# Attention output accumulation: one PSUM bank per block, hi and lo value products summed in PSUM, normalisation moved from GpSimd to VectorE

A Trainium2 kernel in raw Bass, reviewed for correctness before it was run.

## The reference

~~~python
import numpy as np
import jax
import jax.numpy as jnp
def _softmax(x, axis=-1):
    return jax.nn.softmax(x, axis=axis)
def _gelu(x):
    return jax.nn.gelu(x, approximate=True)
def _silu(x):
    return jax.nn.silu(x)
def _sigmoid(x):
    return jax.nn.sigmoid(x)
def _layernorm(x, axis=-1, eps=1e-05):
    m = jnp.mean(x, axis=axis, keepdims=True)
    v = jnp.var(x, axis=axis, keepdims=True)
    return (x - m) / jnp.sqrt(v + eps)
def _scatter_add(tgt, idx, src, axis=0):
    return tgt.at[idx].add(src)
def _segment_sum(src, seg, n):
    return jax.ops.segment_sum(src, seg, n)
kernel_name = 'mk_seq_postln_d1_jaxref_r4_418f78'
def setup_inputs(seed: int=0):
    np.random.seed(seed)
    _w = jnp.asarray
    def _L0_attn_setup():
        import jax, jax.numpy as jnp
        import numpy as np
        D_HEAD = 64
        MASK_FILL = -1000000.0
        key = jax.random.key(seed)
        ks = jax.random.split(key, 5)
        batch, seq, d_model, n_heads, d_head = (4, 512, 256, 16, D_HEAD)
        bound_qkv = float(np.sqrt(6.0 / (d_model + n_heads * d_head)))
        bound_out = float(np.sqrt(6.0 / (d_head + n_heads * d_model)))
        return {'resid': jax.random.normal(ks[0], (batch, seq, d_model), dtype=jnp.float32), 'W_Q': jax.random.uniform(ks[1], (d_model, n_heads, d_head), jnp.float32, -bound_qkv, bound_qkv), 'W_K': jax.random.uniform(ks[2], (d_model, n_heads, d_head), jnp.float32, -bound_qkv, bound_qkv), 'W_V': jax.random.uniform(ks[3], (d_model, n_heads, d_head), jnp.float32, -bound_qkv, bound_qkv), 'W_out': jax.random.uniform(ks[4], (d_head, n_heads, d_model), jnp.float32, -bound_out, bound_out), 'b_out': jnp.zeros((d_model,), dtype=jnp.float32)}
    _L0_attn_in = _L0_attn_setup()
    def _L0_ffn_setup():
        import jax, jax.numpy as jnp
        import numpy as np
        B, S, H, F, G = (8, 512, 256, 1024, 128)
        EPS = 1e-05
        def _dequant(q, scales, g):
            K, N = q.shape
            w = (q.astype(jnp.float32) - 128.0).reshape(K // g, g, N) * scales[:, None, :]
            return w.reshape(K, N)
        key = jax.random.key(seed)
        ks = jax.random.split(key, 8)
        x = jax.random.normal(ks[0], (B, S, H), dtype=jnp.float32)
        ln_gamma = jnp.ones((H,), jnp.float32)
        ln_beta = jnp.zeros((H,), jnp.float32)
        fc1_q = jax.random.randint(ks[1], (H, F), 0, 64, dtype=jnp.int32)
        fc2_q = jax.random.randint(ks[2], (F, H), 0, 64, dtype=jnp.int32)
        fc1_scales = jax.random.uniform(ks[3], (H // G, F), jnp.float32) * 0.02 + 0.001
        fc2_scales = jax.random.uniform(ks[4], (F // G, H), jnp.float32) * 0.02 + 0.001
        fc1_bias = jax.random.normal(ks[5], (F,), jnp.float32) * 0.02
        fc2_bias = jax.random.normal(ks[6], (H,), jnp.float32) * 0.02
        return {'x': x, 'ln_gamma': ln_gamma, 'ln_beta': ln_beta, 'fc1_q': fc1_q, 'fc1_scales': fc1_scales, 'fc1_bias': fc1_bias, 'fc2_q': fc2_q, 'fc2_scales': fc2_scales, 'fc2_bias': fc2_bias}
    _L0_ffn_in = _L0_ffn_setup()
    _d = {'L0_attn_resid': _L0_attn_in['resid'], 'L0_attn_W_Q': _L0_attn_in['W_Q'], 'L0_attn_W_K': _L0_attn_in['W_K'], 'L0_attn_W_V': _L0_attn_in['W_V'], 'L0_attn_W_out': _L0_attn_in['W_out'], 'L0_attn_b_out': _L0_attn_in['b_out'], 'L0_ffn_ln_gamma': _L0_ffn_in['ln_gamma'], 'L0_ffn_ln_beta': _L0_ffn_in['ln_beta'], 'L0_ffn_fc1_q': _L0_ffn_in['fc1_q'], 'L0_ffn_fc1_scales': _L0_ffn_in['fc1_scales'], 'L0_ffn_fc1_bias': _L0_ffn_in['fc1_bias'], 'L0_ffn_fc2_q': _L0_ffn_in['fc2_q'], 'L0_ffn_fc2_scales': _L0_ffn_in['fc2_scales'], 'L0_ffn_fc2_bias': _L0_ffn_in['fc2_bias']}
    _x0 = _d['L0_attn_resid']
    _d['L0_attn_resid'] = jax.random.normal(jax.random.fold_in(jax.random.key(seed), 1), (2, 2048, 256), dtype=_x0.dtype)
    del _x0
    return _d
def reference(L0_attn_resid, L0_attn_W_Q, L0_attn_W_K, L0_attn_W_V, L0_attn_W_out, L0_attn_b_out, L0_ffn_ln_gamma, L0_ffn_ln_beta, L0_ffn_fc1_q, L0_ffn_fc1_scales, L0_ffn_fc1_bias, L0_ffn_fc2_q, L0_ffn_fc2_scales, L0_ffn_fc2_bias):
    def _L0_attn_ref(resid, W_Q, W_K, W_V, W_out, b_out):
        import jax, jax.numpy as jnp
        import numpy as np
        D_HEAD = 64
        MASK_FILL = -1000000.0
        seq = resid.shape[1]
        d_head = W_Q.shape[-1]
        q = jnp.einsum('bsd,dhk->bshk', resid, W_Q)
        k = jnp.einsum('bsd,dhk->bshk', resid, W_K)
        v = jnp.einsum('bsd,dhk->bshk', resid, W_V)
        scores = jnp.einsum('bqhk,bkhd->bhqd', q, k.astype(q.dtype)) if False else jnp.einsum('bqhc,bshc->bhqs', q, k)
        scores = scores / jnp.sqrt(jnp.asarray(d_head, dtype=scores.dtype))
        causal_mask = jnp.triu(jnp.ones((seq, seq), dtype=bool), k=1)
        scores = jnp.where(causal_mask, MASK_FILL, scores)
        probs = jax.nn.softmax(scores, axis=-1)
        z = jnp.einsum('bhqs,bshc->bqhc', probs, v)
        out = jnp.einsum('bqhc,chd->bqd', z, W_out) + b_out
        return out
    def _L0_ffn_ref(x, ln_gamma, ln_beta, fc1_q, fc1_scales, fc1_bias, fc2_q, fc2_scales, fc2_bias):
        import jax, jax.numpy as jnp
        import numpy as np
        B, S, H, F, G = (8, 512, 256, 1024, 128)
        EPS = 1e-05
        def _dequant(q, scales, g):
            K, N = q.shape
            w = (q.astype(jnp.float32) - 128.0).reshape(K // g, g, N) * scales[:, None, :]
            return w.reshape(K, N)
        residual = x
        mu = jnp.mean(x, axis=-1, keepdims=True)
        var = jnp.mean(jnp.square(x - mu), axis=-1, keepdims=True)
        h = (x - mu) * jax.lax.rsqrt(var + EPS) * ln_gamma + ln_beta
        hf = h.reshape(-1, H)
        w1 = _dequant(fc1_q, fc1_scales, G)
        y = hf @ w1 + fc1_bias
        y = jax.nn.silu(y)
        w2 = _dequant(fc2_q, fc2_scales, G)
        z = y @ w2 + fc2_bias
        return residual + 0.5 * z.reshape(residual.shape)
    x = L0_attn_resid
    x = _layernorm(x + _L0_attn_ref(x, L0_attn_W_Q, L0_attn_W_K, L0_attn_W_V, L0_attn_W_out, L0_attn_b_out), axis=-1)
    x = _layernorm(x + _L0_ffn_ref(x, L0_ffn_ln_gamma, L0_ffn_ln_beta, L0_ffn_fc1_q, L0_ffn_fc1_scales, L0_ffn_fc1_bias, L0_ffn_fc2_q, L0_ffn_fc2_scales, L0_ffn_fc2_bias), axis=-1)
    return x
_drawn_inputs = setup_inputs
def setup_inputs(seed=0):
    import zlib
    import numpy as np
    out = dict(_drawn_inputs(seed))
    spreads = {'L0_attn_b_out': (0.0, 0.8), 'L0_ffn_ln_gamma': (1.0, 0.2), 'L0_ffn_ln_beta': (0.0, 0.1)}
    factors = {'L0_attn_W_Q': 5.286,
     'L0_attn_W_K': 6.896,
     'L0_attn_W_V': 3.309,
     'L0_attn_W_out': 3.902,
     'L0_ffn_fc1_bias': 50.369,
     'L0_ffn_fc2_bias': 200.0}
    for name, (base, spread) in spreads.items():
        noise = np.random.default_rng([zlib.crc32(name.encode()), seed]).standard_normal(out[name].shape)
        drawn = base * np.exp(spread * noise) if base else spread * noise
        out[name] = jnp.asarray(drawn.astype(out[name].dtype))
    for name, factor in factors.items():
        out[name] = (out[name] * factor).astype(out[name].dtype)
    return out
~~~

## The kernel before

This version passed the check below.

Parts that the change does not touch are left out, as marked.

~~~python
from contextlib import ExitStack
import concourse.bass as bass
from concourse import mybir
F32 = mybir.dt.float32
F32R = mybir.dt.float32r
BF16 = mybir.dt.bfloat16
F16 = mybir.dt.float16
I32 = mybir.dt.int32
ALU = mybir.AluOpType
ACT = mybir.ActivationFunctionType
AX = mybir.AxisListType
P = 128
B, S, D = 2, 2048, 256
H, C = 16, 64
F, G = 1024, 128
DT = D // P
FT = F // P
PAIRS = H // 2
UNITS = B * PAIRS
ST = S // P
QB = 512
NQ = S // QB
NBLK = 2 * NQ
TPB = QB // P
VW = 2 * C + 1
VS = VW + 1
START = 1
LAG = 3
NP = 5
NEG = -1.0e30
TINY = 2.0 ** -60
EXPONENT = 0x7F800000
EPS = 1e-5
SCALE = C ** -0.5
SCORE = 16.0
SHIFT = 5.545177444479562 * SCORE
TOKB = B * NQ
def block_of(n):
    return n % 2, n // 2
SLOTS = [(n, s) for n in range(NBLK) for s in range(2 * (block_of(n)[1] + 1))]
SLOT0 = [min(i for i, (m, _) in enumerate(SLOTS) if m == n) for n in range(NBLK)]
SLOTN = [max(i for i, (m, _) in enumerate(SLOTS) if m == n) for n in range(NBLK)]
NSLOT = len(SLOTS)
def chunks_of(n):
    q = block_of(n)[1]
    return [("chunk", n, t, c) for c in range(q + 1) for t in range(TPB)]
def chunk_width(n, t, c):
    return QB if c < block_of(n)[1] else P * (t + 1)
def slot_tiles(n, s):
    first = TPB * block_of(n)[1]
    keys = (2 * s, 2 * s + 1) if 2 * s < first else (first, first + 3) if 2 * s == first else (first + 1, first + 2)
    return [(i, k, max(0, k - first)) for i, k in enumerate(keys)]
def slot_cols(n, s):
    (_, _, f), (_, _, g) = slot_tiles(n, s)
    return slice(P * f, 2 * QB - P * g)
def tile_col(u, f, t):
    return P * t if u == 0 else QB + P * (t - f)
def last_slot_tile(n, t):
    return max((n, s, i) for m, s in SLOTS if m == n for i, _, f in slot_tiles(n, s) if f <= t)
GROUP_LIST = [("q", 0), ("q", 1), ("q", 2), ("k", 0), ("k", 1), ("k", 2), ("q", 3), ("k", 3)]
GROUPS = len(GROUP_LIST)
EARLY, LATE = {27: 0, 29: 1, 31: 2, 34: 3, 36: 4, 38: 5}, {0: 6, 1: 7}
V_STEPS = [7, 11, 16, 19]
FIRST_MAXIMA, TAIL_MAXIMA = {37: 3, 38: 3, 39: 3}, [2, 2, 1]
AHEAD_SLOTS, TAIL_SCORES = 2, [0, 1, 3]
DVE_SHARE = 0.80
AHEAD_BLOCKS = 2
MAXES = 4
RINGS = 3
LANES = 3
FIRST_W = 2
PEAKS = 1 + 3 * PAIRS + 1
X_PEAK = [0, PEAKS - 1]
W_STEPS = {12: 2, 16: 3, 20: 4, 24: 5, 28: 6, 32: 7}
X_PEAK_STEPS = [4, 8, 12, 16]
X_SPLIT_STEPS = [4, 10, 14, 22]
def step_base(i):
    pe = 0.43 * sum(TPB - f for _, _, f in slot_tiles(*SLOTS[i])) / TPB
    dve = 0.0
    if i >= LAG:
        pe += 0.112 * sum(TPB - f for _, _, f in slot_tiles(*SLOTS[i - LAG]))
        if i - LAG in SLOTN:
            dve += 0.9
    groups = (i in EARLY) + (i in LATE)
    pe, dve = pe + 1.3 * groups, dve + 1.4 * groups
    pe, dve = pe + 0.2 * FIRST_MAXIMA.get(i, 0), dve + 0.6 * FIRST_MAXIMA.get(i, 0)
    if i in V_STEPS:
        pe, dve = pe + 1.4, dve + 1.4
    return pe, dve
def chunk_cost(x):
    return 0.08 + 0.00105 * chunk_width(*x[1:])
def first_maxima():
    chunks, turns = chunks_of(0) + chunks_of(1) + chunks_of(2), []
    order = []
    for x in chunks:
        order.append(x)
        if turns and order[-3] == chunks_of(turns[0])[-1]:
            order.append(("turn", turns.pop(0)))
        if x == chunks_of(x[1])[-1]:
            turns.append(x[1])
    return order[:sum(FIRST_MAXIMA.values()) + sum(TAIL_MAXIMA)]
def spread_chunks():
    steps = [[] for _ in SLOTS]
    waiting = [x for n in range(NBLK) for x in chunks_of(n) if x not in first_maxima()]
    credit = 0.0
    time = [step_base(i)[0] for i in range(NSLOT)]
    for i in range(NSLOT):
        need = max([sum(chunk_cost(x) for x in waiting if x[1] <= n) * time[i] / sum(time[i:SLOT0[n] - 2])
                    for n in range(1, NBLK) if SLOT0[n] - 2 > i] + [0.0])
        credit = min(credit, 0.3) + DVE_SHARE * time[i] - step_base(i)[1]
        done = 0.0
        while waiting and waiting[0][1] <= SLOTS[i][0] + AHEAD_BLOCKS:
            cost = chunk_cost(waiting[0])
            if done + cost / 2 > max(need, credit):
# ... lines 115 to 125 left out
SPREAD = spread_chunks()
# ... lines 127 to 194 left out
ORDER = first_order() + [x for m in range(UNITS) for x in pair_order(m)]
def places(kinds):
    counted = [x for x in ORDER if x[0] in kinds]
    return {x: r for r, x in enumerate(counted)}
RING_AT = places(("chunk", "turn", "values", "group", "peaks", "scales"))
LANE_AT = places(("scores", "out"))
def peaks_before(at):
    seen = ORDER[:ORDER.index(at)]
    return sum((x[0] in ("w_peak", "x_peak")) + (x[0] == "x_peak" and x[3] == NQ - 1) for x in seen)
def lane_place(what, m, i, u=0):
    return LANE_AT[(what, m, i, u) if what == "scores" else (what, m, i)]
def attention(nc, shared, early_in, xT, wqkv, zT_dram, wout):
    with ExitStack() as ctx:
        def sb(name, shape, dt=F32):
            return ctx.enter_context(nc.sbuf_tensor(name, shape, dt))
        def sem(name):
            return ctx.enter_context(nc.semaphore(name))
# ... lines 212 to 217 left out
        qa = sb("qa", [P, 2, S], F16)
        qb = sb("qb", [P, 2, S], F16)
        ka = sb("ka", [P, 2, S], F16)
        kb = sb("kb", [P, 2, S], F16)
        x_raw = shared[0][:, :].rearrange("p (u d t) -> p u d t", u=NQ, d=DT)
        x_hi = sb("x_hi", [P, B, DT, S], F16)
        x_lo = sb("x_lo", [P, B, DT, S], F16)
        w_raw_first = shared[1][:, 0:FIRST_W * DT * 3 * P].rearrange("p (g d n) -> p g d n", g=FIRST_W, d=DT)
        w_raw_rest = sb("w_raw_rest", [P, PAIRS - FIRST_W, DT, 3 * P])
        w_hi = sb("w_hi", [P, PAIRS, DT, 3 * P], F16)
        w_lo = sb("w_lo", [P, PAIRS, DT, 3 * P], F16)
        v = sb("v", [P, 2, ST, 2, VS], F16)
        p_full = sb("p_full", [P, NP, 2 * QB])
        p_hi = sb("p_hi", [P, NP, 2 * QB], F16)
        p_lo = sb("p_lo", [P, NP, 2 * QB], F16)
        row_max = sb("row_max", [P, MAXES, TPB, NQ])
        neg_max = sb("neg_max", [P, 2, TPB])
        z_rcp = sb("z_rcp", [P, TPB])
        z_sum = sb("z_sum", [P, TPB, C])
        z_pair = sb("z_pair", [P, ST, 2, C])
        z_T = sb("z_T", [P, NQ, QB])
        x_peak = sb("x_peak", [P, NQ])
        peak = sb("peak", [P, PEAKS])
        top = sb("top", [PEAKS, 1])
        top_diag = sb("top_diag", [PEAKS, PEAKS])
        bound = sb("bound", [P, PEAKS])
        power = sb("power", [P, PEAKS], I32)
        scale = sb("scale", [P, PEAKS], I32)
        qk_power = sb("qk_power", [P, PAIRS])
        q_scale = sb("q_scale", [P, B, PAIRS])
        z_scale = sb("z_scale", [P, B, PAIRS])
        psum = ctx.enter_context(nc.psum_tensor("psum", [P, 8, QB], F32))
        LANE, RING, Z = 0, LANES, LANES + RINGS
        passed = sem("passed")
        consts = sem("consts")
        shift_rows = sem("shift_rows")
        x_loaded, w_loaded = [sem(f"x_loaded{u}") for u in range(NQ)], [sem("w_loaded0"), sem("w_loaded1")]
        peaked, topped, scaled = sem("peaked"), sem("topped"), sem("scaled")
        x_hi_done, x_split = sem("x_hi_done"), sem("x_split")
        w_hi_done, w_split = sem("w_hi_done"), sem("w_split")
        hi_ready = sem("hi_ready")
        copied = [sem("copied0"), sem("copied1")]
        v_hi_ready, v_ready = sem("v_hi_ready"), sem("v_ready")
        lane_ready, lane_read = sem("lane_ready"), sem("lane_read")
        ring_ready, ring_read = sem("ring_ready"), sem("ring_read")
        neg_ready = sem("neg_ready")
        probs_split = sem("probs_split")
        slot_used = sem("slot_used")
        z_read = sem("z_read")
        z_done = sem("z_done")
        z_stored = sem("z_stored")
        block = ctx.enter_context(nc.Block())
        SHIFT_ROWS = 6
        CONSTS = 13
        def reach(eng, semaphore, value):
            if value > 0:
                eng.wait_ge(semaphore, value)
        def w_raw(p):
            return w_raw_first[:, p, :, :] if p < FIRST_W else w_raw_rest[:, p - FIRST_W, :, :]
        def lane_bank(a):
            return psum[:, LANE + a % LANES, :]
        @block.sync
        def _(sp):
            def load_w(p0, p1):
                dst = w_raw_rest if p0 else w_raw_first
                sp.dma_start(dst[:, :, :, :], wqkv[p0:p1, :, :, :].rearrange("g p d n -> p g d n")
                             ).then_inc(w_loaded[int(p0 > 0)], 16)
            def load_x(b, u):
                if b:
                    sp.wait_ge(x_split, NQ)
                sp.dma_start(x_raw[:, u, :, :],
                             xT[b:b + 1, :, :, QB * u:QB * u + QB].rearrange("b p d s -> (b p) d s")).then_inc(x_loaded[u], 16)
            def copy_group(m, g):
                kind, u = GROUP_LIST[g]
                cols = slice(QB * u, QB * u + QB)
                at = m * GROUPS + g
                reach(sp, copied[at % 2], 32 * (at // 2))
                for h in range(2):
                    sp.sem_inc(passed, 1)
                    sp.wait_ge(hi_ready, at * 2 + h + 1)
                    sp.sem_inc(passed, 1)
                    src, other = slice(C * h, C * h + C), slice(C - C * h, 2 * C - C * h)
                    a = (qa if kind == "q" else ka)[src, h, cols]
                    dst = qb[src, h, cols] if kind == "q" else ka[other, h, cols]
                    sp.dma_start(dst, a).then_inc(copied[at % 2], 16)
            def store(m):
                if m == UNITS - 1:
# ... lines 305 to 307 left out
                    sp.dma_start(shared[1][:, :].rearrange("p (g d) -> p g d", g=PAIRS), wout).then_inc(early_in, 16)
                sp.wait_ge(lane_read, lane_place("out", m, NQ - 1) + 1)
                sp.sem_inc(passed, 1)
                b, p = m // PAIRS, m % PAIRS
# ... lines 312 to 322 left out
            sp.wait_ge(z_stored, 16 * UNITS)
        @block.gpsimd
        def _(pool):
            nc.gpsimd.memset(ident[:, :], 0.0).then_inc(consts, 1)
            nc.gpsimd.memset(ident_b[:, :], 0.0).then_inc(consts, 1)
            nc.gpsimd.memset(mask_q[:, :], 0.0).then_inc(consts, 1)
            nc.gpsimd.memset(mask_k[:, :], 0.0).then_inc(consts, 1)
            nc.gpsimd.memset(row_sel[:, :, :], 0.0).then_inc(consts, 1)
            nc.gpsimd.memset(ones[:, :], 1.0).then_inc(consts, 1)
            nc.gpsimd.memset(v[:, :, :, :, 0:1], 1.0).then_inc(consts, 1)
            nc.gpsimd.memset(v[:, :, :, :, VW:VS], 0.0).then_inc(consts, 1)
            pool.wait_ge(consts, 8)
            for m in (ident, ident_b):
                nc.gpsimd.affine_select(out=m[:, :], in_=m[:, :], compare_op=ALU.not_equal, fill=1.0, base=0,
                                        pattern=[[-1, P]], channel_multiplier=1).then_inc(consts, 1)
            nc.gpsimd.affine_select(out=mask_q[:, :], in_=mask_q[:, :], compare_op=ALU.is_ge, fill=NEG, base=0,
                                    pattern=[[-1, P]], channel_multiplier=1).then_inc(consts, 1)
            nc.gpsimd.affine_select(out=mask_k[:, :], in_=mask_k[:, :], compare_op=ALU.is_ge, fill=NEG, base=0,
                                    pattern=[[1, P]], channel_multiplier=-1).then_inc(consts, 1)
            nc.gpsimd.affine_select(out=row_sel[:, :, :], in_=row_sel[:, :, :], compare_op=ALU.not_equal, fill=1.0 / SCORE,
                                    base=0, pattern=[[-1, TPB], [0, P]], channel_multiplier=1).then_inc(consts, 1)
            rows = [(b[r:r + C, h, :], 0.0) for h, r in ((0, C), (1, 0)) for b in (qb, kb)]
            rows += [(kb[r:r + TPB, h, :], SCORE) for h, r in ((0, C), (1, 0))]
            pool.wait_ge(consts, CONSTS)
            for k, (dst, value) in enumerate(rows):
                if k:
                    pool.wait_ge(shift_rows, k)
                nc.gpsimd.memset(dst, value).then_inc(shift_rows, 1)
            pool.wait_ge(shift_rows, SHIFT_ROWS)
            def low_probs(m, i):
                at = m * NSLOT + i
                cols = slot_cols(*SLOTS[i])
                pool.wait_ge(lane_read, lane_place("scores", m, i, 1) + 1)
                nc.gpsimd.tensor_tensor(p_lo[:, at % NP, cols], p_full[:, at % NP, cols], p_hi[:, at % NP, cols],
                                        ALU.subtract).then_inc(probs_split, 1)
            def normalise(m, n):
                h, q = block_of(n)
                pool.wait_ge(z_read, m * NBLK + n + 1)
                if m:
                    pool.wait_ge(lane_ready, lane_place("out", m - 1, q) + 1)
                nc.gpsimd.tensor_tensor(z_pair[:, TPB * q:TPB * q + TPB, h, :], z_sum[:, :, :],
                                        z_rcp[:, :].unsqueeze(2).to_broadcast([P, TPB, C]), ALU.mult).then_inc(z_done, 1)
            for what, m, *x in ORDER:
                if what == "scores" and x[1] == 1:
                    low_probs(m, x[0])
                if what == "outputs":
                    normalise(m, *x)
        @block.scalar
        def _(act):
            def split_x(b, u):
                act.wait_ge(scaled, 1 if b == 0 else 3)
                nc.scalar.activation(x_hi[:, b, :, QB * u:QB * u + QB], x_raw[:, u, :, :], ACT.Copy,
                                     scale=scale[:, X_PEAK[b]:X_PEAK[b] + 1].bitcast(F32)).then_inc(x_hi_done, 1)
            def split_w(p):
                act.wait_ge(scaled, 1 if p < FIRST_W else 2)
                for k in range(3):
                    cols, s = slice(P * k, P * k + P), 1 + 3 * p + k
                    nc.scalar.activation(w_hi[:, p, :, cols], w_raw(p)[:, :, cols], ACT.Copy,
                                         scale=scale[:, s:s + 1].bitcast(F32)).then_inc(w_hi_done, 1)
            def group(m, g):
                kind, u = GROUP_LIST[g]
                r = RING_AT[("group", m, g)]
                act.wait_ge(ring_ready, r + 1)
                bank = psum[:, RING + r % RINGS, :]
                for h in range(2):
                    rows = slice(C * h, C * h + C)
# ... lines 389 to 395 left out
            def probs(m, i, u):
                at, a = m * NSLOT + i, lane_place("scores", m, i, u)
                _, _, f = slot_tiles(*SLOTS[i])[u]
                to = slice(tile_col(u, f, f), tile_col(u, f, TPB))
                if u == 0:
                    reach(act, slot_used, at - NP + 1)
                act.wait_ge(lane_ready, a + 1)
                nc.scalar.activation(p_hi[:, at % NP, to], lane_bank(a)[:, P * f:QB], ACT.Exp, scale=1.0 / SCORE)
                nc.scalar.activation(p_full[:, at % NP, to], lane_bank(a)[:, P * f:QB], ACT.Exp,
                                     scale=1.0 / SCORE).then_inc(lane_read, 1)
            def out_rows(m, q):
                a = lane_place("out", m, q)
                reach(act, z_stored, 16 * m)
                act.wait_ge(lane_ready, a + 1)
                nc.scalar.activation(z_T[:, q, :], lane_bank(a), ACT.Copy,
                                     scale=z_scale[:, m // PAIRS, m % PAIRS:m % PAIRS + 1]).then_inc(lane_read, 1)
# ... lines 412 to 423 left out
        def _(dve):
            def bank_of(r):
                return psum[:, RING + r % RINGS, :]
            def values(r, m, u):
                t = slice(TPB * u, TPB * u + TPB)
# ... lines 429 to 433 left out
            def chunk(r, m, n, t, c):
                nc.vector.reduce_max(row_max[:, n % MAXES, t, c:c + 1], bank_of(r)[:, 0:chunk_width(n, t, c)],
                                     AX.X).then_inc(ring_read, 1)
                if ("chunk", n, t, c) == chunks_of(n)[-1]:
                    dve.wait_ge(ring_read, r + 1)
                    nc.vector.tensor_reduce(neg_max[:, n % 2, :], row_max[:, n % MAXES, :, 0:block_of(n)[1] + 1],
                                            axis=AX.X, op=ALU.max, negate=True).then_inc(neg_ready, 1)
            def turn(r, m, n):
                h, q = block_of(n)
                r0 = C if h == 0 else 0
                nc.vector.scalar_tensor_tensor(
                    out=qb[r0:r0 + TPB, h, QB * q:QB * q + QB].rearrange("r (t c) -> r t c", t=TPB),
                    in0=bank_of(r)[0:TPB, 0:P].unsqueeze(1).to_broadcast([TPB, TPB, P]), scalar=SHIFT,
                    in1=row_sel[:, :, :], op0=ALU.add, op1=ALU.mult).then_inc(ring_read, 1)
            def group(r, m, g):
                kind, u = GROUP_LIST[g]
                cols = slice(QB * u, QB * u + QB)
                for h in range(2):
                    dve.wait_ge(hi_ready, (m * GROUPS + g) * 2 + h + 1)
                    src, other = slice(C * h, C * h + C), slice(C - C * h, 2 * C - C * h)
                    if kind == "q":
                        last = nc.vector.scalar_tensor_tensor(
                            out=qa[other, h, cols], in0=bank_of(r)[src, :],
                            scalar=q_scale[src, m // PAIRS, m % PAIRS:m % PAIRS + 1], in1=qa[src, h, cols],
                            op0=ALU.mult, op1=ALU.subtract)
                    else:
                        last = nc.vector.tensor_tensor(kb[src, h, cols], bank_of(r)[src, :], ka[src, h, cols], ALU.subtract)
                last.then_inc(ring_read, 1)
            def outputs(m, n):
                dve.wait_ge(slot_used, m * NSLOT + SLOTN[n] + 1)
                reach(dve, z_done, m * NBLK + n)
                z = psum[:, Z:Z + 2, 0:2 * VW].rearrange("p k (t w) -> p k t w", t=2)
                nc.vector.reciprocal(z_rcp[:, :].rearrange("p (k t) -> p k t", k=2), z[:, :, :, 0])
                nc.vector.tensor_reduce(z_sum[:, :, :].rearrange("p (k t) c -> p k t c", k=2),
                                        z[:, :, :, 1:VW].rearrange("p k t (a c) -> p k t c a", a=2),
                                        axis=AX.X, op=ALU.add).then_inc(z_read, 1)
            def x_peaks(m, b, u):
                dve.wait_ge(x_loaded[u], 16 * b + 16)
                nc.vector.tensor_reduce(x_peak[:, u:u + 1], x_raw[:, u, :, :], axis=AX.XY, op=ALU.max,
                                        apply_absolute_value=True).then_inc(peaked, 1)
                if u == NQ - 1:
                    dve.wait_ge(peaked, peaks_before(("x_peak", m, b, u)) + 1)
                    nc.vector.reduce_max(peak[:, X_PEAK[b]:X_PEAK[b] + 1], x_peak[:, :], AX.X).then_inc(peaked, 1)
            def w_peaks(p):
                dve.wait_ge(w_loaded[int(p >= FIRST_W)], 16)
                nc.vector.tensor_reduce(peak[:, 1 + 3 * p:4 + 3 * p], w_raw(p).rearrange("p d (k n) -> p k d n", k=3),
                                        axis=AX.XY, op=ALU.max, apply_absolute_value=True).then_inc(peaked, 1)
            counted = [0]
            def step(instruction):
                counted[0] += 1
                instruction.then_inc(topped, 1)
                dve.wait_ge(topped, counted[0])
            def peaks(r, c0, c1):
                n = c1 - c0
                step(nc.vector.reduce_max(top[0:n, :], bank_of(r)[0:n, 0:P], AX.X))
                nc.vector.tensor_scalar(top_diag[0:n, 0:n], ident[0:n, 0:n], top[0:n, :], None, ALU.mult).then_inc(ring_read, 1)
            def scales(r, c0, c1):
                step(nc.vector.tensor_scalar(bound[:, c0:c1], bank_of(r)[:, 0:c1 - c0], TINY, None, ALU.max))
# ... lines 492 to 497 left out
                if batch == 0:
                    step(nc.vector.scalar_tensor_tensor(out=qk_power[:, pairs], in0=w_powers[:, pairs, 0], scalar=SCORE * SCALE / 16.0,
                                                        in1=w_powers[:, pairs, 1], op0=ALU.mult, op1=ALU.mult))
                x_power = powers[:, X_PEAK[batch]:X_PEAK[batch] + 1]
                nc.vector.tensor_scalar(q_scale[:, batch, pairs], qk_power[:, pairs], x_power, x_power, ALU.mult, ALU.mult)
                step(nc.vector.tensor_scalar(z_scale[:, batch, pairs], w_powers[:, pairs, 2], x_power, 0.25, ALU.mult, ALU.mult))
                dve.sem_inc(scaled, 1)
                dve.sem_inc(ring_read, 1)
            def split_x(b, u):
                dve.wait_ge(x_hi_done, b * NQ + u + 1)
                nc.vector.scalar_tensor_tensor(out=x_lo[:, b, :, QB * u:QB * u + QB], in0=x_raw[:, u, :, :],
                                               scalar=scale[:, X_PEAK[b]:X_PEAK[b] + 1].bitcast(F32),
                                               in1=x_hi[:, b, :, QB * u:QB * u + QB], op0=ALU.mult,
                                               op1=ALU.subtract).then_inc(x_split, 1)
            def split_w(p):
# ... lines 513 to 548 left out
        def _(pe):
# ... lines 550 to 576 left out
            def chunk(r, m, n, t, c):
# ... lines 578 to 581 left out
                if t == 0 and h == 0:
                    g = max(GROUP_LIST.index(("q", q)), GROUP_LIST.index(("k", c)))
                    pe.wait_ge(ring_read, RING_AT[("group", m, g)] + 1)
                    for at in (m * GROUPS + g - 1, m * GROUPS + g):
                        pe.wait_ge(copied[at % 2], 32 * (at // 2 + 1))
                bank = ring_bank(r)
                last = nc.tensor.matmul(bank[:, 0:w], qa[:, h, P * tile:P * tile + P], ka[:, h, QB * c:QB * c + w],
                                        start=True, stop=not diagonal)
                if diagonal:
                    last = nc.tensor.matmul(bank[:, w - P:w], ident_b[:, :], mask_q[:, :], start=False, stop=True)
                last.then_inc(ring_ready, 1)
            def turn(r, m, n):
                pe.wait_ge(neg_ready, m * NBLK + n + 1)
                nc.tensor.transpose(ring_bank(r)[0:TPB, 0:P], neg_max[:, n % 2, :], ident[:, :]).then_inc(ring_ready, 1)
            def peaks(r, m, c0, c1):
                pe.wait_ge(peaked, peaks_before(("peaks", m, c0, c1)))
                nc.tensor.transpose(ring_bank(r)[0:c1 - c0, 0:P], peak[:, c0:c1], ident[:, :]).then_inc(ring_ready, 1)
            def scales(r, m, c0, c1):
                pe.wait_ge(ring_read, RING_AT[("peaks", m, c0, c1)] + 1)
                nc.tensor.matmul(ring_bank(r)[:, 0:c1 - c0], ones[0:c1 - c0, :], top_diag[0:c1 - c0, 0:c1 - c0], start=True,
                                 stop=True).then_inc(ring_ready, 1)
            def scores(m, i, u):
                n, s = SLOTS[i]
                h, q = block_of(n)
                a = lane_place("scores", m, i, u)
                reach(pe, lane_read, a - LANES + 1)
                _, k, f = slot_tiles(n, s)[u]
                cols = slice(QB * q + P * f, QB * q + QB)
                to = lane_bank(a)[:, P * f:QB]
                keys = slice(P * k, P * k + P)
                nc.tensor.matmul(to, ka[:, h, keys], qa[:, h, cols], start=True, stop=False)
                if s == 0 and u == 0:
                    pe.wait_ge(ring_read, RING_AT[("turn", m, n)] + 1)
                last = nc.tensor.matmul(to, kb[:, h, keys], qb[:, h, cols], start=False, stop=k < TPB * q)
                if k >= TPB * q:
                    last = nc.tensor.matmul(to[:, 0:P], ident_b[:, :], mask_k[:, :], start=False, stop=True)
                last.then_inc(lane_ready, 1)
            def products(m, i, u):
                n, s = SLOTS[i]
                h, q = block_of(n)
                at = m * NSLOT + i
                if u == 0:
                    pe.wait_ge(probs_split, at + 1)
                    if i == 0:
                        pe.wait_ge(ring_read, RING_AT[("values", m, NQ - 1)] + 1)
                _, k, f = slot_tiles(n, s)[u]
                for t in range(f, TPB):
                    if k == 0 and t == 0:
                        reach(pe, z_read, m * NBLK + n)
                    z = psum[:, Z + t // 2, VW * (t % 2):VW * (t % 2) + VW]
                    cols = slice(tile_col(u, f, t), tile_col(u, f, t) + P)
                    nc.tensor.matmul(z, p_hi[:, at % NP, cols], v[:, m % 2, k, h, 0:VW], start=(k == 0 and t % 2 == 0),
                                     stop=False, skip_group_check=True)
                    last = nc.tensor.matmul(z[:, 0:1 + C], p_lo[:, at % NP, cols], v[:, m % 2, k, h, 0:1 + C],
                                            start=False, stop=(n, s, u) == last_slot_tile(n, t), skip_group_check=True)
                if u == 1:
                    last.then_inc(slot_used, 1)
            def turn_outputs(m, q):
                a = lane_place("out", m, q)
                pe.wait_ge(z_done, m * NBLK + 2 * q + 2)
                reach(pe, lane_read, a - LANES + 1)
                for u in range(TPB):
                    last = nc.tensor.transpose(lane_bank(a)[:, P * u:P * u + P],
                                               z_pair[:, TPB * q + u, :, :].rearrange("p h c -> p (h c)"), ident[:, :])
                last.then_inc(lane_ready, 1)
            pe.wait_ge(consts, CONSTS)
            for what, m, *x in ORDER:
                if (what, m, *x) in RING_AT:
                    r = RING_AT[(what, m, *x)]
                if what == "chunk":
                    chunk(r, m, *x)
                if what == "turn":
                    turn(r, m, *x)
                if what == "values":
                    values(r, m, *x)
# ... lines 657 to 668 left out
def feed_forward(nc, shared, early_in, x, zT_dram, b_out, gamma, beta, q1, s1, b1, q2, s2, b2, out):
    with ExitStack() as ctx:
        def sb(name, shape, dt=F32):
            return ctx.enter_context(nc.sbuf_tensor(name, shape, dt))
        def sem(name):
            return ctx.enter_context(nc.semaphore(name))
# ... lines 675 to 702 left out
        psum = ctx.enter_context(nc.psum_tensor("psum2", [P, 8, QB], F32))
        WO, HT, FC, ZO = 0, 2, 4, 6
# ... lines 705 to 723 left out
        ZQ = 4
        GQ = PAIRS // ZQ
        W_STEPS = 3
        MLAG = 3
# ... lines 728 to 730 left out
        def _(sp):
# ... lines 732 to 742 left out
            for k in range(DT):
                sp.dma_start(s1s[:, k, :], s1[k:k + 1, :].to_broadcast([P, F])).then_inc(q1_in, 16)
            sp.dma_start(bo_s[:, :], b_out.unsqueeze(0).to_broadcast([P, D])).then_inc(biases_in, 16)
            sp.dma_start(b2_s[:, :], b2.unsqueeze(0).to_broadcast([P, D])).then_inc(biases_in, 16)
            sp.dma_start(gam[:, :], gamma).then_inc(biases_in, 16)
            sp.dma_start(bet[:, :], beta).then_inc(biases_in, 16)
# ... lines 749 to 753 left out
            for k in range(FT):
                sp.dma_start(s2s[:, k, :], s2[k:k + 1, :].to_broadcast([P, D])).then_inc(q2_in, 16)
            load_x(1, 1)
            def store(i, k):
# ... lines 758 to 773 left out
        Z_AT = {4: 0, 5: 1, 6: 2, 7: 3}
        @block.gpsimd
        def _(pool):
            pool.sem_inc(a_split, START)
            nc.gpsimd.memset(identF[:, :], 0.0).then_inc(idF, 1)
            pool.wait_ge(idF, 1)
            nc.gpsimd.affine_select(out=identF[:, :], in_=identF[:, :], compare_op=ALU.not_equal, fill=1.0, base=0,
                                    pattern=[[-1, P]], channel_multiplier=1).then_inc(idF, 1)
            def step(i, k, more):
                for f in range(FT):
                    pool.wait_ge(act_ready, i * FT + f + 1 + START)
                    nc.gpsimd.tensor_tensor(a_lo[:, f, :], a_full[:, f % 2, :], a_hi[:, f, :].bitcast(F32),
                                            ALU.subtract).then_inc(a_split, 1)
            for i in range(2):
                for u in range(ZQ):
                    pool.wait_ge(z_hi_done, i * ZQ + u + 1)
                    nc.gpsimd.tensor_tensor(quarter(z_lo, u), quarter(z_raw, u), quarter(z_hi, u).bitcast(F32),
                                            ALU.subtract).then_inc(z_split, 1)
            pool.wait_ge(w2_high, 1)
            nc.gpsimd.tensor_tensor(w2_lo[:, :, :], w2_full, w2_hi[:, :, :].bitcast(F32), ALU.subtract).then_inc(w2_low, 1)
            over_blocks(pool, step)
        @block.tensor
# ... lines 796 to 856 left out
        def _(act):
# ... lines 858 to 884 left out
            ROOTS_AT = (3, 5)
# ... lines 886 to 898 left out
        def _(dve):
            for started in (wo_read, fc2_read, res_ready):
                dve.sem_inc(started, START)
            class Chain:
                def __init__(self, sem, at):
                    self.sem, self.at = sem, at
                def done(self, instruction):
                    self.at = self.at + 1
                    instruction.then_inc(self.sem, 1)
                    dve.wait_ge(self.sem, self.at)
            def split(chain, full, hi, lo):
                chain.done(nc.vector.tensor_copy(hi, full))
                chain.done(nc.vector.tensor_tensor(lo, full, hi.bitcast(F32), ALU.subtract))
            def dequantise(chain, q, scales):
                chain.done(nc.vector.scalar_tensor_tensor(out=w_full[:, :].rearrange("p (k n) -> p k n", k=q.shape[1]), in0=q,
                                                          scalar=-128.0, in1=scales, op0=ALU.add, op1=ALU.mult))
            def normalise(chain, src, dst, n):
                for t in range(TPB):
                    last = nc.vector.bn_stats(stats[:, t, :], src[:, t, :])
# ... lines 918 to 921 left out
                chain.done(last)
                nc.vector.tensor_scalar(var_e[:, :], mv[:, :, 1], EPS, None, ALU.add).then_inc(var_ready, 1)
                dve.wait_ge(std_ready, n + 1)
                chain.done(nc.vector.reciprocal(rstd[:, :], std[:, :]))
# ... lines 926 to 929 left out
            NORMS, LAST = 9, 3
            def to_norms(i, k, n):
# ... lines 932 to 934 left out
                sums = psum[:, WO:WO + 2, :].rearrange("p k (t d) -> p (k t) d", t=2)
                nc.vector.tensor_tensor(y[:, :, :], sums, xs[:, k, :, :], ALU.add).then_inc(wo_read, 1)
                dve.wait_ge(wo_read, i + 1 + START)
                chain.done(nc.vector.tensor_tensor(ya[:, :, :], y[:, :, :], bo_s[:, :].unsqueeze(1).to_broadcast([P, TPB, D]), ALU.add))
# ... lines 939 to 941 left out
                nc.vector.scalar_tensor_tensor(out=base[:, k, :, :], in0=x1[:, :, :], scalar=2.0,
                                               in1=hb2[:, :].unsqueeze(1).to_broadcast([P, TPB, D]),
                                               op0=ALU.mult, op1=ALU.add).then_inc(first_norms, 1)
            def split_z(i):
                for u in range(ZQ):
# ... lines 947 to 958 left out
            def step(i, k, more):
# ... lines 960 to 969 left out
                nc.vector.scalar_tensor_tensor(out=o[:, :, :], in0=sums, scalar=0.5, in1=base[:, k, :, :],
                                               op0=ALU.mult, op1=ALU.add).then_inc(fc2_read, 1)
                dve.wait_ge(fc2_read, i + 1 + START)
                dve.wait_ge(stored[k], (((i - k) // 2) * 16 if isinstance(i, int) else (i - k) * 8) + START)
# ... lines 974 to 989 left out
def build(nc, x, xT, wqkv, wout, b_out, gamma, beta, q1, s1, b1, q2, s2, b2, out):
    zT_dram = nc.dram_tensor("zT_dram", [TOKB, P, PAIRS, QB], F32, kind="Internal").ap()
    with ExitStack() as ctx:
        shared = [ctx.enter_context(nc.sbuf_tensor(name, [P, n], F32)) for name, n in (("shared_z", PAIRS * QB), ("shared_w", PAIRS * D))]
        early_in = ctx.enter_context(nc.semaphore("early_in"))
        attention(nc, shared, early_in, xT, wqkv, zT_dram, wout)
        feed_forward(nc, shared, early_in, x, zT_dram, b_out, gamma, beta, q1, s1, b1, q2, s2, b2, out)
def kernel(**inputs):
# ... lines 998 to 1014 left out
    d = {n.removesuffix("_dram"): nc.dram_tensor(n, v.shape, mybir.dt.from_np(v.dtype), kind="ExternalInput").ap()
         for n, v in arrays.items()}
    out = nc.dram_tensor("out_dram", (B, S, D), F32, kind="ExternalOutput").ap()
# ... lines 1018 to 1021 left out
~~~

## The change

The change packs the four query tiles of a block, 65 columns each, into a single PSUM bank. The product with the low half of V is accumulated straight onto the columns of the high half, so no later reduction is needed. The two Z banks then alternate between blocks, and TensorE can start the next block while VectorE still reads the last one. VectorE takes the reciprocal of the row sums and multiplies it into `z_pair` directly from PSUM, which removes `z_sum` and a GpSimd step from the chain.

~~~diff
--- before.py
+++ after.py
@@ -23,8 +23,9 @@
 NBLK = 2 * NQ
 TPB = QB // P
 VW = 2 * C + 1
 VS = VW + 1
+VZ = C + 1
 START = 1
 LAG = 3
 NP = 5
 NEG = -1.0e30
@@ -65,8 +66,9 @@
 AHEAD_SLOTS, TAIL_SCORES = 2, [0, 1, 3]
 DVE_SHARE = 0.80
 AHEAD_BLOCKS = 2
 MAXES = 4
+Z_BANKS = 2
 RINGS = 3
 LANES = 3
 FIRST_W = 2
 PEAKS = 1 + 3 * PAIRS + 1
@@ -232,9 +234,8 @@
         p_lo = sb("p_lo", [P, NP, 2 * QB], F16)
         row_max = sb("row_max", [P, MAXES, TPB, NQ])
         neg_max = sb("neg_max", [P, 2, TPB])
         z_rcp = sb("z_rcp", [P, TPB])
-        z_sum = sb("z_sum", [P, TPB, C])
         z_pair = sb("z_pair", [P, ST, 2, C])
         z_T = sb("z_T", [P, NQ, QB])
         x_peak = sb("x_peak", [P, NQ])
         peak = sb("peak", [P, PEAKS])
@@ -262,9 +263,9 @@
         ring_ready, ring_read = sem("ring_ready"), sem("ring_read")
         neg_ready = sem("neg_ready")
         probs_split = sem("probs_split")
         slot_used = sem("slot_used")
-        z_read = sem("z_read")
+        rcp_ready = sem("rcp_ready")
         z_done = sem("z_done")
         z_stored = sem("z_stored")
         block = ctx.enter_context(nc.Block())
         SHIFT_ROWS = 6
@@ -275,8 +276,10 @@
         def w_raw(p):
             return w_raw_first[:, p, :, :] if p < FIRST_W else w_raw_rest[:, p - FIRST_W, :, :]
         def lane_bank(a):
             return psum[:, LANE + a % LANES, :]
+        def z_bank(at):
+            return psum[:, Z + at % Z_BANKS, 0:TPB * VZ].rearrange("p (t w) -> p t w", t=TPB)
         @block.sync
         def _(sp):
             def load_w(p0, p1):
                 dst = w_raw_rest if p0 else w_raw_first
@@ -354,20 +357,11 @@
                 cols = slot_cols(*SLOTS[i])
                 pool.wait_ge(lane_read, lane_place("scores", m, i, 1) + 1)
                 nc.gpsimd.tensor_tensor(p_lo[:, at % NP, cols], p_full[:, at % NP, cols], p_hi[:, at % NP, cols],
                                         ALU.subtract).then_inc(probs_split, 1)
-            def normalise(m, n):
-                h, q = block_of(n)
-                pool.wait_ge(z_read, m * NBLK + n + 1)
-                if m:
-                    pool.wait_ge(lane_ready, lane_place("out", m - 1, q) + 1)
-                nc.gpsimd.tensor_tensor(z_pair[:, TPB * q:TPB * q + TPB, h, :], z_sum[:, :, :],
-                                        z_rcp[:, :].unsqueeze(2).to_broadcast([P, TPB, C]), ALU.mult).then_inc(z_done, 1)
             for what, m, *x in ORDER:
                 if what == "scores" and x[1] == 1:
                     low_probs(m, x[0])
-                if what == "outputs":
-                    normalise(m, *x)
         @block.scalar
         def _(act):
             def split_x(b, u):
                 act.wait_ge(scaled, 1 if b == 0 else 3)
@@ -459,15 +453,18 @@
                     else:
                         last = nc.vector.tensor_tensor(kb[src, h, cols], bank_of(r)[src, :], ka[src, h, cols], ALU.subtract)
                 last.then_inc(ring_read, 1)
             def outputs(m, n):
+                h, q = block_of(n)
+                at = m * NBLK + n
                 dve.wait_ge(slot_used, m * NSLOT + SLOTN[n] + 1)
-                reach(dve, z_done, m * NBLK + n)
-                z = psum[:, Z:Z + 2, 0:2 * VW].rearrange("p k (t w) -> p k t w", t=2)
-                nc.vector.reciprocal(z_rcp[:, :].rearrange("p (k t) -> p k t", k=2), z[:, :, :, 0])
-                nc.vector.tensor_reduce(z_sum[:, :, :].rearrange("p (k t) c -> p k t c", k=2),
-                                        z[:, :, :, 1:VW].rearrange("p k t (a c) -> p k t c a", a=2),
-                                        axis=AX.X, op=ALU.add).then_inc(z_read, 1)
+                z = z_bank(at)
+                nc.vector.reciprocal(z_rcp[:, :], z[:, :, 0]).then_inc(rcp_ready, 1)
+                if m:
+                    dve.wait_ge(lane_ready, lane_place("out", m - 1, q) + 1)
+                dve.wait_ge(rcp_ready, at + 1)
+                nc.vector.tensor_tensor(z_pair[:, TPB * q:TPB * q + TPB, h, :], z[:, :, 1:VZ],
+                                        z_rcp[:, :].unsqueeze(2).to_broadcast([P, TPB, C]), ALU.mult).then_inc(z_done, 1)
             def x_peaks(m, b, u):
                 dve.wait_ge(x_loaded[u], 16 * b + 16)
                 nc.vector.tensor_reduce(x_peak[:, u:u + 1], x_raw[:, u, :, :], axis=AX.XY, op=ALU.max,
                                         apply_absolute_value=True).then_inc(peaked, 1)
@@ -626,17 +623,20 @@
                         pe.wait_ge(ring_read, RING_AT[("values", m, NQ - 1)] + 1)
                 _, k, f = slot_tiles(n, s)[u]
                 for t in range(f, TPB):
                     if k == 0 and t == 0:
-                        reach(pe, z_read, m * NBLK + n)
-                    z = psum[:, Z + t // 2, VW * (t % 2):VW * (t % 2) + VW]
+                        reach(pe, z_done, m * NBLK + n - Z_BANKS + 1)
+                    z = z_bank(m * NBLK + n)[:, t, :]
                     cols = slice(tile_col(u, f, t), tile_col(u, f, t) + P)
-                    nc.tensor.matmul(z, p_hi[:, at % NP, cols], v[:, m % 2, k, h, 0:VW], start=(k == 0 and t % 2 == 0),
+                    last = (n, s, u) == last_slot_tile(n, t)
+                    nc.tensor.matmul(z, p_hi[:, at % NP, cols], v[:, m % 2, k, h, 0:VZ], start=(k == 0 and t == 0),
                                      stop=False, skip_group_check=True)
-                    last = nc.tensor.matmul(z[:, 0:1 + C], p_lo[:, at % NP, cols], v[:, m % 2, k, h, 0:1 + C],
-                                            start=False, stop=(n, s, u) == last_slot_tile(n, t), skip_group_check=True)
+                    nc.tensor.matmul(z[:, 1:VZ], p_hi[:, at % NP, cols], v[:, m % 2, k, h, VZ:VW], start=False,
+                                     stop=False, skip_group_check=True)
+                    done = nc.tensor.matmul(z, p_lo[:, at % NP, cols], v[:, m % 2, k, h, 0:VZ],
+                                            start=False, stop=last, skip_group_check=True)
                 if u == 1:
-                    last.then_inc(slot_used, 1)
+                    done.then_inc(slot_used, 1)
             def turn_outputs(m, q):
                 a = lane_place("out", m, q)
                 pe.wait_ge(z_done, m * NBLK + 2 * q + 2)
                 reach(pe, lane_read, a - LANES + 1)
~~~

## The check

The check is the build for the chip, then a run in the instruction-level simulator with its race detector on. The run must end, and the outputs must be finite and agree with the reference within bounds. The ways it can end:

A. it passes
B. a data race: two accesses to the same memory (SBUF, PSUM or DRAM) that nothing orders, a PSUM bank conflict among them
C. a semaphore race: a wait that different increments can meet, or an increment or clear that is not ordered with a wait and can change what the wait sees
D. deadlock or hang: instructions wait on each other for ever, whether the build finds the cycle, the simulator stops, or the run times out
E. NaN or inf turns up in an output or on the way
F. wrong values: finite, but they differ from the reference by more than the check allows
G. a read of memory that was never written or still holds another tile's data, or an access out of bounds
H. the build refuses the kernel: no space, an operand or instruction that the hardware rules do not allow, or a check of the builder such as low-precision accumulation
I. the chip stops the program with an error

## The review, before the run

**PSUM accumulation bits.** `z_bank` uses columns 0:260 of bank 6 or 7, and 4 × 65 fp32 fits in 512. `start=(k == 0 and t == 0)` now fires once per block. For q = 0, slot 0 has keys (0, 3). For q > 0 it has keys (0, 1). Either way k = 0 comes first with f = 0, so t = 0 is the block's first write to that bank. The Trainium skill's PSUM page says that such a start clears the bits of the whole bank on the quadrants written. Tiles 1 to 3 therefore overwrite on their first matmul and accumulate afterwards. The old code relied on the same rule for odd `t`. The low-V product into `z[:, 1:VZ]` always follows a matmul that has set those bits.

**Shapes.** `VZ:VW` is 65:129, which is 64 columns and the low half of V. `z[:, 1:VZ]` is also 64 columns. `z[:, :, 0]` is [P, 4], matching `z_rcp`. The multiply is [P, 4, 64] throughout, with one PSUM input and one SBUF input. The fp16 operand starting at element 65 is element-aligned. Safe.

**Numerics.** Per block the result is p_hi·v_hi + p_hi·v_lo + p_lo·v_hi, with column 0 holding p_hi + p_lo. These are the same terms as before, with the last addition moved into fp32 PSUM.

**Z bank reuse.** With at = m·8 + n, TensorE waits `z_done >= at - 1` before its first write. That means blocks 0 to at−2 are normalised, and at−2 is the previous owner of the bank. VectorE reads after `slot_used` reaches the block's last slot. While it reads bank at%2, TensorE can be at most in block at+1, in the other bank. No bank conflict.

**Semaphore counts.** `rcp_ready` and `z_done` each get one increment per block, both from VectorE, 128 in all. The wait `rcp_ready >= at + 1` orders the reciprocal before the multiply. `turn_outputs` waits `m*NBLK + 2*q + 2`, which covers both heads of row block q.

**`z_pair` reuse.** The old GpSimd wait on `lane_ready` for `("out", m - 1, q)` is now on VectorE, before the overwrite. Safe.

**Deadlock.** VectorE can now stall on that `lane_ready` wait, and a stall holds up the ring. This is harmless if `("out", m-1, q)` precedes `("outputs", m, 2q)` in `ORDER`, because each wait then points backwards. `outputs(m, 0)` falls near step 4 of the pair. `pair_order` is not visible, but the old GpSimd wait stood at the same place in `ORDER` and also held back `low_probs`. Three ring banks give some further slack.

**Lost transitive ordering.** VectorE no longer waits on GpSimd through `z_done`. `p_lo` reuse is still ordered by `slot_used`, then ScalarE, then `lane_read`. The visible reuse of Q, K and V is ordered by the ring waits and TensorE order. Nothing shown leaned on the removed waits.

**Least trusted place: `z_rcp`.** There is one buffer, and `reach(dve, z_done, ...)` is gone. The multiply of block at reads it, and the reciprocal of block at+1 writes it, both on VectorE. By TensorE's wait before a block's first write, `slot_used` for at+1 implies only `z_done >= at`, which is block at−1. In the last unit there may be no ring work between blocks 6 and 7, so no semaphore orders this write after read.

VectorE is strict FIFO, so the earlier instruction reads before the later one writes. The Trainium skill's VectorE page measures stale data for a same-engine read after write, which `rcp_ready` covers; it reports no such failure for the reverse order. The successive writes of `z_rcp` are ordered by the `rcp_ready` wait. The remaining doubt is whether the race detector treats a same-engine write after read as ordered. No visible line of the passing version settles that.

**Leftover names.** `z_read` and `z_sum` are gone from every visible use. The builder should accept the operands, and SBUF use falls.

Chances: A 0.70, B 0.15, C 0.02, D 0.05, E 0.01, F 0.03, G 0.01, H 0.02, I 0.01.

Forecast: A

## The result

The version failed with a data race.

~~~text
RaceCondition: Single-core race (core 0)
WRITE(z_rcp) without proper synchronization with prior op READ(z_rcp) which is DVE instruction #2247, but this WRITE is only synchronized with DVE instructions through #2246.
Prior Instruction I-12432 : DVE TensorTensor wait:S[rcp_ready]>=127 out=[dt.float32@z_pair_set+1536:[[2048, 128], [128, 4], [1, 64]]] in=[dt.float32@psum_set+3073:[[4096, 128], [65, 4], [1, 64]], dt.float32@z_rcp_set:[[4, 128], [1, 4], [0, 64]]] op=AluOpType.mult  update:S[z_done]++1
Current Instruction I-12434 : DVE Reciprocal wait:S[slot_used]>=640 out=[dt.float32@z_rcp_set:[[4, 128], [1, 4]]] in=[dt.float32@psum_set+3584:[[4096, 128], [65, 4]]]  update:S[rcp_ready]++1
~~~

## The repair

A later version passed the same check. Against the failing version:

~~~diff
--- before.py
+++ after.py
@@ -228,19 +228,19 @@
         w_raw_rest = sb("w_raw_rest", [P, PAIRS - FIRST_W, DT, 3 * P])
         w_hi = sb("w_hi", [P, PAIRS, DT, 3 * P], F16)
         w_lo = sb("w_lo", [P, PAIRS, DT, 3 * P], F16)
         v = sb("v", [P, 2, ST, 2, VS], F16)
         p_full = sb("p_full", [P, NP, 2 * QB])
         p_hi = sb("p_hi", [P, NP, 2 * QB], F16)
         p_lo = sb("p_lo", [P, NP, 2 * QB], F16)
         row_max = sb("row_max", [P, MAXES, TPB, NQ])
         neg_max = sb("neg_max", [P, 2, TPB])
-        z_rcp = sb("z_rcp", [P, TPB])
+        z_rcp = sb("z_rcp", [P, 2, TPB])
         z_pair = sb("z_pair", [P, ST, 2, C])
         z_T = sb("z_T", [P, NQ, QB])
         x_peak = sb("x_peak", [P, NQ])
         peak = sb("peak", [P, PEAKS])
         top = sb("top", [PEAKS, 1])
         top_diag = sb("top_diag", [PEAKS, PEAKS])
         bound = sb("bound", [P, PEAKS])
         power = sb("power", [P, PEAKS], I32)
         scale = sb("scale", [P, PEAKS], I32)
@@ -452,24 +452,24 @@
                             op0=ALU.mult, op1=ALU.subtract)
                     else:
                         last = nc.vector.tensor_tensor(kb[src, h, cols], bank_of(r)[src, :], ka[src, h, cols], ALU.subtract)
                 last.then_inc(ring_read, 1)
             def outputs(m, n):
                 h, q = block_of(n)
                 at = m * NBLK + n
                 dve.wait_ge(slot_used, m * NSLOT + SLOTN[n] + 1)
                 z = z_bank(at)
-                nc.vector.reciprocal(z_rcp[:, :], z[:, :, 0]).then_inc(rcp_ready, 1)
+                nc.vector.reciprocal(z_rcp[:, at % 2, :], z[:, :, 0]).then_inc(rcp_ready, 1)
                 if m:
                     dve.wait_ge(lane_ready, lane_place("out", m - 1, q) + 1)
                 dve.wait_ge(rcp_ready, at + 1)
                 nc.vector.tensor_tensor(z_pair[:, TPB * q:TPB * q + TPB, h, :], z[:, :, 1:VZ],
-                                        z_rcp[:, :].unsqueeze(2).to_broadcast([P, TPB, C]), ALU.mult).then_inc(z_done, 1)
+                                        z_rcp[:, at % 2, :].unsqueeze(2).to_broadcast([P, TPB, C]), ALU.mult).then_inc(z_done, 1)
             def x_peaks(m, b, u):
                 dve.wait_ge(x_loaded[u], 16 * b + 16)
                 nc.vector.tensor_reduce(x_peak[:, u:u + 1], x_raw[:, u, :, :], axis=AX.XY, op=ALU.max,
                                         apply_absolute_value=True).then_inc(peaked, 1)
                 if u == NQ - 1:
                     dve.wait_ge(peaked, peaks_before(("x_peak", m, b, u)) + 1)
                     nc.vector.reduce_max(peak[:, X_PEAK[b]:X_PEAK[b] + 1], x_peak[:, :], AX.X).then_inc(peaked, 1)
             def w_peaks(p):
                 dve.wait_ge(w_loaded[int(p >= FIRST_W)], 16)
~~~

## Which parts matter

Each of these was run through the same check:

- only the part of the repair at lines 237 to 237 (from `z_rcp = sb("z_rcp", [P, TPB])`) of the failing version: was refused by the build ("AssertionError: reciprocal free size mismatch: AP[0] has 8 elements per partition, AP[1] has 4 elements per partition /   line 995, in build: attention(nc, shared, early_in, xT, wqkv, zT_dram, wout) /   line 417, in attention: @block.vector")
- only the part of the repair at lines 461 to 461 (from `nc.vector.reciprocal(z_rcp[:, :], z[:, :, 0]).then_inc(rcp_ready, 1)`) of the failing version: was refused by the build ("IndexError: too many indices for AP: access pattern is 2-dimensional, but 3 were indexed /   line 995, in build: attention(nc, shared, early_in, xT, wqkv, zT_dram, wout) /   line 417, in attention: @block.vector")
- only the part of the repair at lines 466 to 466 (from `z_rcp[:, :].unsqueeze(2).to_broadcast([P, TPB, C]), ALU.mult).then_inc`) of the failing version: was refused by the build ("IndexError: too many indices for AP: access pattern is 2-dimensional, but 3 were indexed /   line 995, in build: attention(nc, shared, early_in, xT, wqkv, zT_dram, wout) /   line 417, in attention: @block.vector")
- the repair without its part at lines 237 to 237 (from `z_rcp = sb("z_rcp", [P, TPB])`) of the failing version: was refused by the build ("IndexError: too many indices for AP: access pattern is 2-dimensional, but 3 were indexed /   line 995, in build: attention(nc, shared, early_in, xT, wqkv, zT_dram, wout) /   line 417, in attention: @block.vector")
- the repair without its part at lines 461 to 461 (from `nc.vector.reciprocal(z_rcp[:, :], z[:, :, 0]).then_inc(rcp_ready, 1)`) of the failing version: was refused by the build ("AssertionError: reciprocal free size mismatch: AP[0] has 8 elements per partition, AP[1] has 4 elements per partition /   line 995, in build: attention(nc, shared, early_in, xT, wqkv, zT_dram, wout) /   line 417, in attention: @block.vector")
- the repair without its part at lines 466 to 466 (from `z_rcp[:, :].unsqueeze(2).to_broadcast([P, TPB, C]), ALU.mult).then_inc`) of the failing version: was refused by the build ("ValueError: Cannot broadcast to fewer dimensions /   line 995, in build: attention(nc, shared, early_in, xT, wqkv, zT_dram, wout) /   line 417, in attention: @block.vector")

## Why

The fault is the single buffer `z_rcp = sb("z_rcp", [P, TPB])` together with the removal of `reach(dve, z_done, m * NBLK + n)` from `outputs`.

In the earlier version GpSimd read `z_rcp` and raised `z_done`. VectorE waited for every earlier block's `z_done` before it wrote the next reciprocal. After the change VectorE both writes and reads `z_rcp`, and no wait in `outputs` takes the removed one's place. The new wait, `dve.wait_ge(rcp_ready, at + 1)`, orders a block's reciprocal before its own multiply. It says nothing about that multiply and the next reciprocal.

The report can be counted out. `NSLOT` is 2 × (2 + 4 + 6 + 8) = 40 and `UNITS` is 16, so `slot_used>=640` belongs to the last block: m = 15, n = 7, at = 127. `rcp_ready>=127` belongs to at = 126, that is m = 15, n = 6. The offsets agree: `psum_set+3073` is bank 6, column 1; `psum_set+3584` is bank 7, column 0; `z_pair_set+1536` is q = 3, h = 0.

The reciprocal of block 127 waits for 640 increments of `slot_used`. Before its first product of that block, TensorE waited for `z_done >= 127 - 2 + 1 = 126`. That covers the multiplies of blocks 0 to 125. The multiply of block 126 makes increment 127, so it is not covered.

VectorE's own wait `rcp_ready>=127` covers the reciprocal of block 126. This fits the tool's numbers: the multiply is `#2247`, and the write is synchronised only "through #2246". The multiply's read of `z_rcp` and the next reciprocal's write are therefore unordered as the detector counts.

TensorE's `z_done` wait before a block's first product leaves every pair of neighbouring blocks open in the same way. Why the report names the last pair is not settled. It would fit that, elsewhere, other waits cover the multiply, such as `dve.wait_ge(ring_read, r + 1)` in `chunk` on VectorE or, for some pairs, the `z_done` wait of `turn_outputs` on TensorE. The full `ORDER` is not printed, and only one report is shown.

The repair gives `z_rcp` two halves, `z_rcp = sb("z_rcp", [P, 2, TPB])`, and uses `z_rcp[:, at % 2, :]` in both the reciprocal and the multiply. Neighbouring blocks then touch different bytes. A half is written again at block at + 2. Its `slot_used` wait follows TensorE's wait for `z_done >= at + 1`, which includes the multiply of block at. The existing semaphores therefore order the reuse, so this is a cure and not merely a silenced check.

The repair consists of those three lines only. Each proper part that was run, whether one line alone or two without the third, was refused by the build over shapes or indexing. Those runs show that the three lines belong together; they do not separate causes. The PSUM packing, the extra low-V matmul and the `z_done` wait on TensorE are unchanged in the version that passed.

Putting `reach(dve, z_done, at)` back before the reciprocal should also order the pair, at the price of a wait: not run.

## On a chip

Harm on a chip is not shown. The Trainium skill's PSUM page calls the VectorE queue strict FIFO, and its VectorE page measures stale data for a read after a write on that engine; neither reports a later write overtaking an earlier read. By those pages the detector may be the only one to object, but no run on a chip is shown.

## The review in hindsight

The review found the place and the arithmetic: "`slot_used` for at+1 implies only `z_done >= at`, which is block at−1". It even pointed at blocks 6 and 7 of the last unit. It then chose A and gave B 0.15.

What went wrong is the weight that the forecast gave to "VectorE is strict FIFO, so the earlier instruction reads before the later one writes." That may hold on a chip, but the forecast used the queue's order in place of an ordering the race detector recognises. Nothing had been checked that lets the detector accept it, and the review said so itself: "No visible line of the passing version settles that." A suspicion left open on the exact condition of the check deserved more than 0.15.

The code offered hints. The removed `reach(dve, z_done, m * NBLK + n)` was the visible wait that protected `z_rcp`, so "Nothing shown leaned on the removed waits" was not true of this buffer; the review's next paragraph, on `z_rcp`, did notice the removal. The passing version also waits on its own engine between plain writes: `pool.wait_ge(shift_rows, k)` stands between memsets on GpSimd. The last two memsets rewrite rows of `kb`, which is a write after a write, so it hints without proving, but it speaks against treating engine order as enough.

The other findings agree with the repaired version, which passed with those parts unchanged.

## What to carry to other kernels

When a consumer moves onto the producer's engine and a cross-engine wait is deleted, list every buffer that wait protected, including the write of the next trip after the read of this one. For each reuse, count which increment the next writer's waits really cover; here 126 was covered and 127 was needed. Here the race detector did not accept VectorE's program order alone for a write after a read. If a second buffer is the remedy, check that some wait of the next writer covers the read of the trip before last; here TensorE's `z_done` wait did, through `slot_used`.
